# A change to a kernel

A Trainium2 kernel in raw Bass. Each change is traced through the code before it is run; then its result is given, and at the end why.

## The inputs

From the reference program:

~~~python
kernel_name = 'mk_sandwich_d1_jaxref_r2_826f98'
_drawn_inputs = setup_inputs
def setup_inputs(seed: int=0):
    np.random.seed(seed)
    _w = jnp.asarray
    def _L0_attn_setup():
        import math
        import jax, jax.numpy as jnp
        import numpy as np
        N_HEAD = 16
        STEP_DIM = 4
        def _make_mask(T):
            m = jnp.tril(jnp.ones((T, T), dtype=jnp.float32))
            cols = jnp.arange(T)
            keep_col = cols % STEP_DIM != STEP_DIM - 1
            return m * keep_col[None, :].astype(jnp.float32)
        key = jax.random.key(seed)
        ks = jax.random.split(key, 9)
        B, T, C = (2, 1024, 512)
        s = 1.0 / math.sqrt(C)
        return {'x': jax.random.normal(ks[0], (B, T, C), dtype=jnp.float32), 'Wq': jax.random.normal(ks[1], (C, C), dtype=jnp.float32) * s, 'bq': jnp.zeros((C,), dtype=jnp.float32), 'Wk': jax.random.normal(ks[2], (C, C), dtype=jnp.float32) * s, 'bk': jnp.zeros((C,), dtype=jnp.float32), 'Wv': jax.random.normal(ks[3], (C, C), dtype=jnp.float32) * s, 'bv': jnp.zeros((C,), dtype=jnp.float32), 'Wp': jax.random.normal(ks[4], (C, C), dtype=jnp.float32) * s, 'bp': jnp.zeros((C,), dtype=jnp.float32)}
    _L0_attn_in = _L0_attn_setup()
    def _L0_ffn_setup():
        import jax, jax.numpy as jnp
        import numpy as np
        NUM_OPS, B, T, D = (8, 8, 256, 512)
        key = jax.random.key(seed)
        k1, k2, k3, k4 = jax.random.split(key, 4)
        x = jax.random.normal(k1, (B, T, D), dtype=jnp.float32)
        W = jax.random.normal(k2, (NUM_OPS, D, D), dtype=jnp.float32) * 0.02
        b = jnp.zeros((NUM_OPS, D), dtype=jnp.float32)
        logits = 0.001 * jax.random.normal(k3, (NUM_OPS,), dtype=jnp.float32)
        u = jax.random.uniform(k4, (NUM_OPS,), dtype=jnp.float32, minval=1e-06, maxval=1.0 - 1e-06)
        return {'x': x, 'W': W, 'b': b, 'logits': logits, 'u': u}
    _L0_ffn_in = _L0_ffn_setup()
    _d = {'L0_attn_x': _L0_attn_in['x'], 'L0_attn_Wq': _L0_attn_in['Wq'], 'L0_attn_bq': _L0_attn_in['bq'], 'L0_attn_Wk': _L0_attn_in['Wk'], 'L0_attn_bk': _L0_attn_in['bk'], 'L0_attn_Wv': _L0_attn_in['Wv'], 'L0_attn_bv': _L0_attn_in['bv'], 'L0_attn_Wp': _L0_attn_in['Wp'], 'L0_attn_bp': _L0_attn_in['bp'], 'L0_ffn_W': _L0_ffn_in['W'], 'L0_ffn_b': _L0_ffn_in['b'], 'L0_ffn_logits': _L0_ffn_in['logits'], 'L0_ffn_u': _L0_ffn_in['u']}
    _x0 = _d['L0_attn_x']
    _d['L0_attn_x'] = jax.random.normal(jax.random.fold_in(jax.random.key(seed), 1), (4, 2048, 512), dtype=_x0.dtype)
    del _x0
    return _d
def setup_inputs(seed=0):
    import zlib
    import numpy as np
    out = dict(_drawn_inputs(seed))
    spreads = {'L0_attn_bq': (0.0, 0.1),
     'L0_attn_bk': (0.0, 0.1),
     'L0_attn_bv': (0.0, 0.1),
     'L0_attn_bp': (0.0, 0.1),
     'L0_ffn_b': (0.0, 0.1)}
    factors = {}
    for name, (base, spread) in spreads.items():
        noise = np.random.default_rng([zlib.crc32(name.encode()), seed]).standard_normal(out[name].shape)
        drawn = base * np.exp(spread * noise) if base else spread * noise
        out[name] = jnp.asarray(drawn.astype(out[name].dtype))
    for name, factor in factors.items():
        out[name] = (out[name] * factor).astype(out[name].dtype)
    return out
~~~

## The kernel

This version passes the check below. Parts that the changes do not touch are left out, as marked.

~~~python
import concourse.bass as bass
from concourse import mybir
from contextlib import ExitStack
def on_pe(j, sb):
    return sb >= 3 * j or sb % 3 == 1
def chunks(w):
    out, at = [], 0
    while w - at > 512:
        n = min(512, w - at - 96)
        out.append((at, n))
        at += n
    out.append((at, w - at))
    return out
def added(j):
    return [s for s in range(1, 3 * j) if not on_pe(j, s)]
def sum_blocks(j):
    return [s for s in range(j > 0, 3 * j + 1) if on_pe(j, s)] + (["acc"] if j else []) + [3 * j + 1, 3 * j + 2]
def p_blocks(NB, NJ):
    buf, first, before, held = {}, {}, {}, {}
    last, acc = 2, 0
    for u in range(NB * NJ):
        for g in range(4):
            new = [i for i in range(3) if i not in (acc, last)][0]
            ring = [last, acc]
            acc = first[u, g] = new
            for sb in range(3 * (u % NJ) + 3):
                last = acc if sb == 0 else ring[(sb - 1) % 2]
                buf[u, g, sb] = last
                if last in held:
                    before[u, g, sb] = held[last]
                held[last] = u, g, sb
    return buf, first, before
class Order:
    LAG = {"pe": 150, "act": 250, "dve": 220, "gp": 200, "sp": 2600, "hbm": 0}
    BANKS = 6
    MOST = {"psW": 2, "psM": 3, "psS": 4}
    TURNS = {"open": 1, "SC2": 1, "QKH": 2, "XP": 2, "XTF": 2, "MHL": 2, "MROW": 1,
             "XR": 3, "SC": 1}
    def __init__(self, NB, NJ):
        self.NJ, self.NU = NJ, NB * NJ
        self.P_WAS = p_blocks(NB, NJ)[2]
        self.steps, self.bank, self.emptier = {}, {}, {}
        self.startup()
        for u in range(self.NU):
            self.front(u)
            self.attend(u)
            self.finish(u)
        self.pe, self.act, self.dve, self.gp, self.sp, self.hbm = ([] for _ in range(6))
        self.run()
    def add(self, engine, rank, ns, name, needs=(), takes=()):
        self.steps[engine, *name] = (rank, ns, needs, takes)
    def startup(self):
        add = self.add
# ... lines 54 to 67 left out
        for n, at in enumerate((-89, -90, -40, -39, 0.1)):
            add("dve", at, 2250, ("wmax", n), [("hbm", "land", n), ("dve", "consts")])
        add("dve", -88, 200, ("bmax",), [("hbm", "land", "b"), ("dve", "consts")])
        for n, at in enumerate((-87, -38, 0.2)):
# ... lines 72 to 76 left out
        for n, at in ((1, -60), (0, -55)):
# ... lines 78 to 80 left out
        for n, at in ((2, -36), (3, 0.3), (4, 0.4)):
# ... lines 82 to 86 left out
        add("dve", 0.5, 3200, ("fold", 2), [("dve", "fold", 1), ("dve", "wlow", 3), ("dve", "wlow", 4), ("dve", "scales", 2)])
    def moments(self, k, u, r, rank, after):
        self.add("dve", rank, 1060, ("stats", k, u, r), after)
        self.add("gp", rank, 600, ("rstd", k, u, r), [("dve", "stats", k, u, r), ("dve", "consts")])
    def turn(self, k, u, r, rank, after, before=()):
        add = self.add
        add("dve", rank, 340, ("cast", k, u, r), after, [("XP", ("pe", "turn", k, u, r))])
        add("gp", rank, 1115, ("low", k, u, r), [("dve", "cast", k, u, r)])
        add("pe", rank, 600, ("turn", k, u, r), [("gp", "low", k, u, r), ("dve", "ident"), *before],
            [("psW", ("act", "unturn", k, u, r)), ("open", ("pe", "turn", k, u, r))])
    def project(self, job, rank, n, ns, needs):
        for kt in range(4):
            self.add("pe", rank, 3 * n / 2.4 + (220 if kt == 3 and job[0] in "pf" else 10), ("proj", job, kt),
                     [("pe", "proj", job, kt - 1)] if kt else needs,
                     [] if kt else [("psW", ("act", "evac", job)), ("open", ("pe", "proj", job, 3))])
        self.add("act", rank, ns, ("evac", job), [("pe", "proj", job, 3)],
                 [("SC2", ("gp", "rest", job))] if job[0] in "qk" else [])
    def front(self, u):
        add, NJ, j = self.add, self.NJ, u % self.NJ
        s = 4 * u
        used = [("pe", "proj", job, 3) for job in self.users(u - 1)] if u else []
        for r in range(4):
            at = s - 3.0 + 0.1 * r if u else -95 + r
            add("sp", s - 6 if u else -100 + r / 4, 650, ("load_x", u, r), [("gp", "low", 1, u - 1, r)] if u else [])
            self.moments(0, u, r, at - 1, [("sp", "load_x", u, r)])
            add("dve", at - 1, 455, ("norm", 0, u, r), [("gp", "rstd", 0, u, r)])
            self.turn(1, u, r, at, [("dve", "norm", 0, u, r)], used)
            add("act", at, 1050, ("unturn", 1, u, r), [("pe", "turn", 1, u, r)])
        turned = [("act", "unturn", 1, u, r) for r in range(4)]
        for mt in range(4):
            for which in "kq":
                job = (which, u, mt)
# ... lines 119 to 134 left out
    def users(u):
        return [(w, u, m) for w in "kq" for m in range(4)] + [("v", u, a) for a in range(3)]
    def attend(self, u):
        add, j = self.add, u % self.NJ
# ... lines 139 to 190 left out
    def last_use(self, u, g, sb, a):
        j = u % self.NJ
        if sb in sum_blocks(j):
            return "pe", "sum", u, g, sb
        return ("pe", "sum", u, g, "acc") if sb == 0 else ("gp", "add", u, g, sb, a)
    def finish(self, u):
        add, s = self.add, 4 * u + 4
        for r in range(4):
# ... lines 199 to 206 left out
            self.moments(2, u, r, at, [("gp", "add_x", u, r)])
            add("dve", at, 455, ("norm", 2, u, r), [("gp", "rstd", 2, u, r)])
            self.turn(2, u, r, at, [("dve", "norm", 2, u, r)])
            add("act", at, 905, ("unturn", 2, u, r), [("pe", "turn", 2, u, r)], [("XTF", ("pe", "proj", ("f", u, r), 3))])
            self.project(("f", u, r), at, 512, 590, [("act", "unturn", 2, u, r), ("dve", "wlow", 4), ("dve", "fold", 2)])
            self.moments(3, u, r, at, [("act", "evac", ("f", u, r))])
            add("dve", at, 455, ("norm", 3, u, r), [("gp", "rstd", 3, u, r)])
            add("gp", at, 1228, ("add_y", u, r), [("dve", "norm", 3, u, r)])
# ... lines 215 to 217 left out
        for key, (_, _, needs, _) in self.steps.items():
# ... lines 219 to 225 left out
        for key, n in left.items():
# ... lines 227 to 230 left out
        turns, through = {t: [] for t in self.TURNS}, {}
        held = [(None, None)] * self.BANKS
        def place(t):
            if sum(kind == t and until not in through for kind, until in held) == self.MOST[t]:
                return None
            empty = [(through.get(until, 0), b) for b, (_, until) in enumerate(held) if until is None or until in through]
            return min(empty)[1] if empty else None
        def can(t):
            if t in self.MOST:
                return place(t) is not None
            return len(turns[t]) < self.TURNS[t] or turns[t][-self.TURNS[t]] in through
# ... lines 242 to 282 left out
    def __init__(self, e):
        self.e, self.seen = e, {}
    def wait_ge(self, sem, value):
        if self.seen.get(sem.name, 0) < value:
            self.e.wait_ge(sem, value)
            self.seen[sem.name] = value
def sandwich_block(nc, x, Wq, bq, Wk, bk, Wv, bv, Wp, bp, Wf, bf, logits, uni, cf, cb, out):
    F32 = mybir.dt.float32
    F16 = mybir.dt.float16
# ... lines 292 to 294 left out
    ALU = mybir.AluOpType
    ACT = mybir.ActivationFunctionType
    AX = mybir.AxisListType
    RMAX = bass.bass_isa.ReduceOp.max
    NB, T, C = x.shape
    H, D = 16, 32
    NJ = T // 512
    NU = NB * NJ
    MW = 176
    T0 = (0, 168, 336)
    EPS = 1e-5
    XS = 256.0
    SM = float(2.0 ** 15)
    ctx = ExitStack()
    with ctx:
        def sb(name, shape, dt):
            return ctx.enter_context(nc.sbuf_tensor(name, shape, dt))
        WH = sb("WH", [128, 5, 4, 512], F16)
        WL = sb("WL", [128, 5, 4, 512], F16)
        KST = sb("KST", [128, H, 384 * NJ], F16)
        QST = sb("QST", [128, H, 512], F16)
        V = sb("V", [128, 3 * (NJ + 1), 512], F32)
        XB = sb("XB", [128, 4, 512], F32)
        XT = sb("XT", [128, 8, 512], F16)
        XTH, XTL = XT[:, 0:4, :], XT[:, 4:8, :]
        XP = sb("XP", [128, 2, 2, 512], F16)
        XF = sb("XF", [128, 2, 8, 128], F16)
        QKH = sb("QKH", [128, 2, 512], F16)
        QKL = sb("QKL", [128, 2, 512], F16)
        SC = sb("SC", [128, 3, 512], F32)
        RS = sb("RS", [128, 16], F32)
        P = sb("P", [128, 3, 4, 512], F32)
        OTH = sb("OTH", [128, 4, 512], F16)
        OTL = sb("OTL", [128, 4, 512], F16)
        YX = sb("YX", [128, 4, 512], F32)
        XR = sb("XR", [128, 3, 512], F32)
        R3 = sb("R3", [128, 2, 512], BF16)
        ONB = sb("ONB", [128, 128], BF16)
        RC = sb("RC", [128, 2], F32)
        IDF = V[:, 14, 256:384]
        ON8 = V[0:8, 14, 384:512]
        IDH = sb("IDH", [128, 128], F16)
        CB = sb("CB", [128, 128 + 512 + 3 * MW], BF16)
        ONES = sb("ONES", [128, 32], F32)
        MP = sb("MP", [128, NJ, 4, 4, 4], F32)
        MX = sb("MX", [128, 2, 4, 4], F32)
        MHL = sb("MHL", [128, 2, 4, 2, 4], F16)
        MROW = sb("MROW", [8, 512], F16)
        STA = sb("STA", [128, 4, 4, 6], F32)
        MV = sb("MV", [128, 4, 4, 2], F32)
        RR = sb("RR", [128, 4, 3, 4], F32)
        NHALF = sb("NHALF", [128, 1], F32)
        BIA = sb("BIA", [128, 3, 4], F32)
        BIS = sb("BIS", [128, 2, 4], F32)
        WM = sb("WM", [128, 8], F32)
        WMA = sb("WMA", [128, 8], F32)
        WX = sb("WX", [8, 1], F32)
        WD = sb("WD", [8, 8], F32)
        PW = sb("PW", [128, 8], F32)
        BD = sb("BD", [128, 3], F32)
        SW = sb("SW", [128, 8], F32)
        SS = sb("SS", [128, 3], F32)
        CO = sb("CO", [128, 8], F32)
        EX = sb("EX", [128, 2], F32)
        G8 = XR[0:1, 0, 0:80].rearrange("p (k n) -> p k n", n=8)
        GI = XR[0:1, 1, 0:8].bitcast(U32)
        g8 = lambda k: G8[0:1, k, :]
        IDB = CB[:, 0:128]
        MASKM = CB[:, 128:640]
        MASKT = [CB[:, 640 + MW * i:640 + MW * (i + 1)] for i in range(3)]
        stage = [P[:, 0, :, :], P[:, 1, :, :], P[:, 2, :, :], V[:, 3:7, :], V[:, 7:11, :]]
        BVB = V[:, 13, :].rearrange("p (k n) -> p k n", k=4)
        ROUND = V[0:65, 14, 0:256].bitcast(BF16)
        acc = ctx.enter_context(nc.psum_tensor("acc", [128, 6, 512], F32))
        psO = ctx.enter_context(nc.psum_tensor("psO", [128, 512], F32))
        psU = ctx.enter_context(nc.psum_tensor("psU", [128, 512], F32))
        order = Order(NB, NJ)
        def sem(name):
            return ctx.enter_context(nc.semaphore(name))
        p_x, p_w, p_m, p_qk, p_pv, p_u = (sem(n) for n in ("p_x", "p_w", "p_m", "p_qk", "p_pv", "p_u"))
        a_p, a_k, a_w, a_e, a_o, a_m, a_t, a_q, a_v, a_y = (
            sem(n) for n in ("a_p", "a_k", "a_w", "a_e", "a_o", "a_m", "a_t", "a_q", "a_v", "a_y"))
        v_p, v_c, v_w, v_f, v_ln, v_n, v_q, v_m, v_o = (
            sem(n) for n in ("v_p", "v_c", "v_w", "v_f", "v_ln", "v_n", "v_q", "v_m", "v_o"))
        g_ln, g_p, g_q, g_s, g_o, g_r = (sem(n) for n in ("g_ln", "g_p", "g_q", "g_s", "g_o", "g_r"))
# ... lines 380 to 382 left out
        d_x = [sem(f"d_x{r}") for r in range(4)]
        d_r = [sem(f"d_r{i}") for i in range(3)]
        d_o = [sem(f"d_o{i}") for i in range(3)]
        d_qk = {w: [sem(f"d_{w}{m}") for m in range(4)] for w in "qk"}
        d_m = [sem(f"d_m{g}") for g in range(4)]
        WMC = ((slice(0, 2), slice(2, 4), slice(0, 4)), (slice(4, 6), slice(6, 7), slice(4, 7)),
               (slice(7, 8), None, slice(7, 8)))
        READY, IDH_AT, FOLDED = 8, 9, 19
        BIAS = 9 * 16
        def counted(steps, signals):
            total, value = {}, {}
            for s in steps:
                name, n = signals(s)
                if n:
                    total[name] = total.get(name, 0) + n
                    value[s] = total[name]
            return value
        PE = counted(order.pe, lambda s: {
            "proj": ("w", int(s[0] == "proj" and s[2] == 3)), "turn": ("w", 1), "fold": ("w", 1), "allmax": ("x", 1), "allspread": ("x", 1), "peak": ("m", 1),
            "shift": ("m", 1), "score": ("qk", 1), "pv": ("pv", 1), "sum": ("u", 1)}[s[0]])
        AC = counted(order.act, lambda s: ({"q": ("q", 2), "k": ("q", 1), "v": ("v", 1), "p": ("y", 1),
                                            "f": ("y", 1)}[s[1][0]] if s[0] == "evac" else
                                           {"load_b": (None, 0), "choose": ("p", 4), "kconst": ("k", 1),
                                            "whigh": ("w", 4 if s[0] == "whigh" and s[1] < 2 else 1), "exp": ("e", 1),
                                            "out": ("o", 1), "ohigh": ("o", 1), "shift": ("m", 1),
                                            "unturn": ("t", 2 if s[0] == "unturn" and s[1] == 1 else 1)}[s[0]]))
        DV = counted(order.dve, lambda s: {
            "choose": ("p", 4 if s[-1] else 2), "consts": ("c", 8), "ident": ("c", 1), "wmax": ("p", 1), "bmax": ("p", 3),
            "allmax": ("p", 2), "scales": ("p", (16, 12, 6)[s[-1]] if s[0] == "scales" else 0), "wlow": ("w", 4 if s[0] == "wlow" and s[1] < 2 else 1),
            "fold": ("f", 17 if s[-1] == 2 else 1), "stats": ("ln", 4), "norm": ("n", 1), "cast": ("n", 1),
            "high": ("q", 1), "peak": ("m", 1), "peaks": ("m", 3), "invert": ("o", 3)}[s[0]])
        GP = counted(order.gp, lambda s: {
            "rstd": ("ln", 1), "low": ("p", 1), "rest": ("q", 1), "add": ("s", 1),
            "scale": ("o", 1), "olow": ("o", 1), "add_x": ("r", 1), "add_y": ("r", 1)}[s[0]])
        staged = max(DV[s] for s in (("wlow", 0, 3), ("wlow", 1, 3), ("wlow", 2)))
        q_job = [s[1] for s in order.dve if s[0] == "high"]
        q_slot = {s: n for n, s in enumerate(q_job)}
        t_job = [s[1:] for s in order.dve if s[0] == "cast"]
        t_slot = {x: n for n, x in enumerate(t_job)}
        f_slot = {x[1:]: n for n, x in enumerate(y for y in order.act if y[0] == "unturn" and y[1] == 2)}
        f_job = list(f_slot)
        p_buf, p_acc, p_prev = p_blocks(NB, NJ)
        def bank(*step):
            return acc[:, order.bank[step], :]
        def emptied(engine, *step):
            if engine == "dve":
                return {"peak": v_m, "fold": v_f, "allmax": v_p, "scales": v_p}[step[0]], DV[step]
            if step[0] == "evac":
                return {"q": a_q, "k": a_q, "v": a_v, "p": a_y, "f": a_y}[step[1][0]], AC[step]
            return {"exp": a_e, "shift": a_m, "unturn": a_t}[step[0]], AC[step]
        def scored(u, g):
            return max(PE["score", u, g, s_, a] for s_ in range(3 * (u % NJ) + 3) for a in range(4))
        def projected(u):
            return max(PE["proj", x, 3] for x in Order.users(u))
        def turned(u):
            return max(AC["unturn", 1, u, r] for r in range(4))
        def valued(u):
            return max(AC["evac", ("v", u, a)] for a in range(3))
        def exped(u, g, sb_):
            return max(AC["exp", u, g, sb_, a] for a in range(4))
        block = ctx.enter_context(nc.Block())
        @block.sync
        def _(e):
            sp = Lean(e)
            def rows(t, u, r):
                b, j = divmod(u, NJ)
                return t[b, 512 * j + 128 * r:512 * j + 128 * r + 128, :]
            for s in order.sp:
                kind = s[0]
                if kind == "load_x":
                    u, r = s[1:]
                    if u:
                        sp.wait_ge(g_p, GP["low", 1, u - 1, r])
                    e.dma_start(XB[:, r, :], rows(x, u, r)).then_inc(d_x[r], 16)
                elif kind == "load_w":
                    for n, w in ((1, Wk), (0, Wq), (2, Wv)):
                        e.dma_start(stage[n], w.rearrange("(k p) n -> p k n", p=128)).then_inc(d_w[n], 16)
# ... lines 460 to 462 left out
                elif kind == "load_e":
                    sp.wait_ge(v_p, DV["choose", 1])
                    i = e.value_load(GI[0:1, 0:1], min_val=0, max_val=7)
                    e.dma_start(stage[4], Wf[bass.ds(i, 1), :, :].rearrange("a (k p) n -> p (a k) n", p=128)
# ... lines 467 to 469 left out
                elif kind == "kcopy":
                    sp.wait_ge(a_k, 1)
                    for j in range(1, NJ):
                        e.dma_start(KST[96:98, :, 384 * j:384 * j + 384], KST[96:98, :, 0:384]).then_inc(d_k, 16)
# ... lines 474 to 500 left out
                elif kind == "store":
                    u, r = s[1:]
                    n = 4 * u + r
                    sp.wait_ge(g_r, GP["add_y", u, r])
                    e.dma_start(rows(out, u, r), XR[:, n % 3, :]).then_inc(d_o[n % 3], 16)
            for i in range(3):
                sp.wait_ge(d_o[i], 16 * len(range(i, 4 * NU, 3)))
            for g in range(4):
                sp.wait_ge(d_m[g], 32 * NU)
        @block.gpsimd
        def _(e):
            gp = Lean(e)
            for s in order.gp:
                kind = s[0]
                if kind == "rstd":
                    k, u, r = s[1:]
                    gp.wait_ge(v_c, READY)
                    gp.wait_ge(v_ln, DV["stats", k, u, r])
                    e.tensor_tensor(RR[:, k, 1, r:r + 1], RR[:, k, 0, r:r + 1], NHALF[:, :], ALU.pow).then_inc(g_ln, 1)
                elif kind == "low":
                    k, u, r = s[1:]
                    i = t_slot[k, u, r] % 2
                    gp.wait_ge(v_n, DV["cast", k, u, r])
                    src = XB[:, r, :] if k == 1 else XR[:, (4 * u + r) % 3, :]
                    e.tensor_tensor(XP[:, i, 1, :], src, XP[:, i, 0, :], ALU.subtract).then_inc(g_p, 1)
                elif kind == "rest":
                    job = s[1]
                    i, n = q_slot[job] % 2, 384 if job[0] == "k" else 512
                    gp.wait_ge(v_q, DV["high", job])
                    e.tensor_tensor(QKL[:, i, 0:n], SC[:, 2, 0:n], QKH[:, i, 0:n], ALU.subtract).then_inc(g_q, 1)
                elif kind == "add":
                    u, g, sb_, a = s[1:]
                    buf, acc = p_buf[u, g, sb_], p_acc[u, g]
                    gp.wait_ge(a_e, AC["exp", u, g, sb_, a])
                    gp.wait_ge(p_pv, PE["pv", u, g, 0])
                    at = added(u % NJ).index(sb_)
                    if at:
                        gp.wait_ge(g_s, GP["add", u, g, added(u % NJ)[at - 1], a])
                    e.tensor_tensor(P[:, acc, a, :], P[:, acc, a, :], P[:, buf, a, :], ALU.add).then_inc(g_s, 1)
                elif kind == "scale":
# ... lines 541 to 560 left out
        def _(e):
            ac = Lean(e)
            for s in order.act:
# ... lines 564 to 574 left out
                elif kind == "choose":
# ... lines 576 to 581 left out
                    ac.wait_ge(a_p, 3)
                    e.activation(G8[0:1, 6, 1:2], G8[0:1, 6, 0:1], ACT.Ln).then_inc(a_p, 1)
                elif kind == "kconst":
                    ac.wait_ge(v_c, READY)
                    e.activation(KST[96:98, :, 0:384],
                                 ONES[96:98, 0:1].rearrange("p (a n) -> p a n", a=1).broadcast_to([2, H, 384]),
                                 ACT.Copy, scale=SM).then_inc(a_k, 1)
                elif kind == "whigh":
                    n = s[1]
                    ac.wait_ge(v_p, DV["scales", (0, 0, 1, 1, 2)[n]] - (11, 11, 7, 7, 1)[n])
                    if n < 2:
                        c = slice(128 * s[2], 128 * s[2] + 128)
                        for k in range(4):
                            e.activation(WH[:, n, k, c].rearrange("p (d a) -> p a d", a=4),
                                         stage[n][:, k, c].rearrange("p (a d) -> p a d", a=4), ACT.Copy,
                                         scale=SW[:, n:n + 1]).then_inc(a_w, 1)
                    else:
                        e.activation(WH[:, n, :, :].rearrange("p k n -> p (k n)"), stage[n].rearrange("p k n -> p (k n)"),
                                     ACT.Copy, scale=SW[:, n:n + 1]).then_inc(a_w, 1)
                elif kind == "unturn":
                    k, u, r = s[1:]
                    job = ("turn", k, u, r)
                    half = bank(*job).bitcast(F16)
                    ac.wait_ge(p_w, PE[job])
                    if k == 2:
                        at = f_slot[k, u, r]
                        if at > 1:
                            ac.wait_ge(p_w, PE["proj", ("f", *f_job[at - 2][1:]), 3])
                        e.activation(XF[:, at % 2, :, :].rearrange("p k n -> p (k n)"), half, ACT.Copy).then_inc(a_t, 1)
                        continue
                    if u:
                        ac.wait_ge(p_w, projected(u - 1))
                    v4 = half.rearrange("p (k g f) -> p k g f", k=8, f=4)
                    v3 = XT[:, :, 96 * r:96 * r + 96].rearrange("p k (g f) -> p k g f", f=3)
                    v1 = XT[:, :, 384 + 32 * r:416 + 32 * r].rearrange("p k (g f) -> p k g f", f=1)
                    e.activation(v3, v4[:, :, :, 0:3], ACT.Copy).then_inc(a_t, 1)
                    e.activation(v1, v4[:, :, :, 3:4], ACT.Copy).then_inc(a_t, 1)
                elif kind == "evac":
                    job = s[1]
                    name, u, i = job
                    ps = bank("proj", job, 0)
                    ac.wait_ge(p_w, PE["proj", job, 3])
                    if name in "qk":
                        which, n = int(name == "k"), 384 if name == "k" else 512
                        at = q_slot[job]
                        if at:
                            ac.wait_ge(g_q, GP["rest", q_job[at - 1]])
                        if which:
                            e.activation(SC[:, 2, 0:n], ps[:, 0:n], ACT.Identity, bias=BIS[:, 1, i:i + 1],
                                         scale=CO[:, 1:2]).then_inc(a_q, 1)
                        else:
                            v4 = SC[:, 2, :].rearrange("p (g f) -> p g f", f=4)
                            e.activation(v4[:, :, 0:3], ps[:, 0:384].rearrange("p (g f) -> p g f", f=3), ACT.Identity,
                                         bias=BIS[:, 0, i:i + 1], scale=CO[:, 0:1]).then_inc(a_q, 1)
                            e.activation(v4[:, :, 3:4], ps[:, 384:512].rearrange("p (g f) -> p g f", f=1), ACT.Identity,
                                         bias=BIS[:, 0, i:i + 1], scale=CO[:, 0:1]).then_inc(a_q, 1)
# ... lines 638 to 690 left out
        def _(e):
            dv = Lean(e)
            def pow2(o, i):
                return e.tensor_scalar(o.bitcast(I32), i.bitcast(I32), 0x7F800000, None, ALU.bitwise_and, ALU.bypass)
            for s in order.dve:
# ... lines 696 to 708 left out
                elif kind == "choose" and s[1] == 0:
                    at = DV[s] - 2
                    dv.wait_ge(d_lg, 16)
                    e.max(g8(3), g8(0)).then_inc(v_p, 1)
                    dv.wait_ge(v_p, at + 1)
                    e.tensor_scalar(g8(4), g8(0), G8[0:1, 3, 0:1], None, ALU.subtract, ALU.bypass).then_inc(v_p, 1)
                elif kind == "choose":
                    at = DV[s] - 4
                    dv.wait_ge(a_p, 4)
                    e.tensor_scalar(g8(7), g8(4), G8[0:1, 6, 1:2], None, ALU.subtract, ALU.bypass).then_inc(v_p, 1)
                    dv.wait_ge(v_p, at + 1)
                    e.tensor_tensor(g8(7), g8(7), g8(2), ALU.subtract).then_inc(v_p, 1)
                    dv.wait_ge(v_p, at + 2)
                    e.max(g8(8), g8(7)).then_inc(v_p, 1)
                    dv.wait_ge(v_p, at + 3)
                    e.max_index(GI[0:1, :], g8(8), g8(7)).then_inc(v_p, 1)
                elif kind == "stats":
                    k, u, r = s[1:]
                    src = (XB[:, r, :], YX[:, r, :], YX[:, r, :], XR[:, (4 * u + r) % 3, :])[k]
                    scale = (XS, 1.0, XS, 1.0)[k]
                    if k == 0:
                        dv.wait_ge(d_x[r], 16 * (u + 1))
                    elif k == 1:
                        dv.wait_ge(a_y, AC["evac", ("p", u, r)])
                    elif k == 2:
                        dv.wait_ge(g_r, GP["add_x", u, r])
                    else:
                        dv.wait_ge(a_y, AC["evac", ("f", u, r)])
                    at = DV[s] - 4
                    e.bn_stats(STA[:, k, r, :], src).then_inc(v_ln, 1)
                    dv.wait_ge(v_ln, at + 1)
                    e.bn_aggr(MV[:, k, r, :], STA[:, k, r, :]).then_inc(v_ln, 1)
# ... lines 741 to 743 left out
                elif kind == "norm":
# ... lines 745 to 747 left out
                    i = (XB[:, r, :], YX[:, r, :], YX[:, r, :], xr)[k]
                    dv.wait_ge(g_ln, GP["rstd", k, u, r])
                    e.tensor_scalar(o, i, RR[:, k, 2, r:r + 1], RR[:, k, 1, r:r + 1], ALU.add, ALU.mult).then_inc(v_n, 1)
                elif kind == "cast":
                    k, u, r = s[1:]
                    at = t_slot[k, u, r]
                    dv.wait_ge(v_n, DV["norm", 0 if k == 1 else 2, u, r])
                    if at > 1:
                        dv.wait_ge(p_w, PE["turn", *t_job[at - 2]])
                    src = XB[:, r, :] if k == 1 else XR[:, (4 * u + r) % 3, :]
                    e.tensor_copy(XP[:, at % 2, 0, :], src).then_inc(v_n, 1)
                elif kind == "high":
                    job = s[1]
                    at, n = q_slot[job], 384 if job[0] == "k" else 512
                    dv.wait_ge(a_q, AC["evac", job])
                    if at > 1:
                        was, wu, wm = q_job[at - 2]
                        dv.wait_ge(d_qk[was][wm], 48 * (wu + 1))
                    e.tensor_copy(QKH[:, at % 2, 0:n], SC[:, 2, 0:n]).then_inc(v_q, 1)
                elif kind == "peak":
                    u, g, r, a, ci = s[1:]
                    j = u % NJ
                    c0, n = chunks(384 * j + 96 * (r + 1))[ci]
                    dv.wait_ge(p_m, PE[s])
                    if ci == len(chunks(384 * j + 96 * (r + 1))) - 1:
                        dv.wait_ge(d_cb, 16)
# ... lines 774 to 832 left out
                    e.tensor_scalar(WMA[:, all_], bank("allspread", s[1])[:, 0:all_.stop - all_.start], 1e-18, None, ALU.max, ALU.bypass).then_inc(v_p, 1)
# ... lines 834 to 877 left out
                elif kind == "wlow":
# ... lines 879 to 888 left out
                    else:
                        dv.wait_ge(a_w, AC["whigh", n])
                        e.scalar_tensor_tensor(out=WL[:, n, :, :].rearrange("p k n -> p (k n)"),
                                               in0=stage[n].rearrange("p k n -> p (k n)"), scalar=SW[:, n:n + 1],
                                               in1=WH[:, n, :, :].rearrange("p k n -> p (k n)"),
                                               op0=ALU.mult, op1=ALU.subtract).then_inc(v_w, 1)
                elif kind == "fold" and s[1] == 0:
                    dv.wait_ge(d_b, BIAS)
                    dv.wait_ge(v_c, IDH_AT)
                    e.tensor_copy(BVB, BIA[:, 2, :].rearrange("p (k o) -> p k o", o=1).broadcast_to([128, 4, 128])
                                  ).then_inc(v_f, 1)
                elif kind == "fold" and s[1] == 1:
                    dv.wait_ge(p_w, PE["fold",])
                    dv.wait_ge(d_bp, 16)
                    e.tensor_tensor(V[:, 11, :], V[:, 11, :], bank("fold"), ALU.add).then_inc(v_f, 1)
                elif kind == "fold":
                    dv.wait_ge(v_p, DV["scales", 1])
                    e.reciprocal(RC[:, :], CO[:, 3:5]).then_inc(v_f, 1)
                    at = 3
                    for n in range(2):
# ... lines 909 to 925 left out
        def _(e):
            pe = Lean(e)
            for s in order.pe:
                kind = s[0]
                if order.emptier.get(s):
                    pe.wait_ge(*emptied(*order.emptier[s]))
                if kind == "turn":
                    k, u, r = s[1:]
                    half = bank(*s).bitcast(F16)
                    pe.wait_ge(v_c, IDH_AT)
                    pe.wait_ge(g_p, GP["low", k, u, r])
                    i_ = t_slot[k, u, r] % 2
                    for l in range(2):
                        for kt in range(4):
                            i = e.transpose(half[:, 512 * l + 128 * kt:512 * l + 128 * kt + 128],
                                            XP[:, i_, l, 128 * kt:128 * kt + 128], IDH[:, :])
                    i.then_inc(p_w, 1)
                elif kind == "proj":
                    job, kt = s[1:]
                    name, u, i = job
                    c = slice(128 * i, 128 * i + 128)
# ... lines 947 to 959 left out
                    if kt == 0:
                        if name in "qkv":
                            pe.wait_ge(v_w, DV["wlow", 2] if name == "v" else DV["wlow", "qk".index(name), i])
                            pe.wait_ge(a_t, turned(u))
                        elif name == "p":
                            pe.wait_ge(g_o, max(GP["olow", u, g] for g in range(4)))
                            pe.wait_ge(v_w, DV["wlow", 3])
                        else:
                            pe.wait_ge(a_t, AC["unturn", 2, u, i])
                            pe.wait_ge(v_w, DV["wlow", 4])
                    lh, ll, rh, rl = ops
                    e.matmul(o, lh, rh, start=kt == 0, stop=False)
# ... lines 972 to 976 left out
                    if kt == 3:
                        i.then_inc(p_w, 1)
                elif kind == "allmax":
                    pe.wait_ge(v_c, IDH_AT)
                    pe.wait_ge(v_p, max([DV["wmax", n] for n in ((0, 1), (2, 3), (4,))[s[1]]] + [DV["bmax",]]))
                    c = WMC[s[1]][2]
                    e.matmul(bank(*s)[0:c.stop - c.start, 0:128], WM[:, c], IDF, start=True, stop=True).then_inc(p_x, 1)
                elif kind == "allspread":
                    pe.wait_ge(v_p, DV["allmax", s[1]])
                    n = WMC[s[1]][2].stop - WMC[s[1]][2].start
                    e.matmul(bank(*s)[:, 0:n], ON8[0:n, :], WD[0:n, 0:n], start=True, stop=True).then_inc(p_x, 1)
# ... lines 988 to 1056 left out
_INS = ['L0_attn_x', 'L0_attn_Wq', 'L0_attn_bq', 'L0_attn_Wk', 'L0_attn_bk', 'L0_attn_Wv', 'L0_attn_bv',
        'L0_attn_Wp', 'L0_attn_bp', 'L0_ffn_W', 'L0_ffn_b', 'L0_ffn_logits', 'L0_ffn_u']
def kernel(**inputs):
# ... lines 1060 to 1066 left out
    def give(name, a):
        arrays[f"in_{name}_dram"] = a
        args.append(nc.dram_tensor(f"in_{name}_dram", a.shape, _mybir.dt.from_np(a.dtype), kind="ExternalInput").ap())
    for name in _INS:
        give(name, _np.ascontiguousarray(inputs[name]))
    BIG = -1.0e38
    cb = _np.zeros((128, 128 + 512 + 3 * 176), _np.float32)
    cb[:, 0:128] = _np.eye(128)
    key = _np.arange(384)
# ... lines 1076 to 1083 left out
    args.append(nc.dram_tensor("out_0_dram", shape, _mybir.dt.float32, kind="ExternalOutput").ap())
# ... lines 1085 to 1088 left out
~~~

## The check

Each version is built for the chip and then run in the instruction-level simulator with its race detector on. The run must end, and the outputs must be finite and agree with the reference within bounds. A version can fail by a data race, a semaphore race, a deadlock, NaN or inf, wrong values, a read of memory that it has not written, or a refusal by the build. The simulator fills memory that was never written with NaN and refuses most reads of bytes that still belong to an earlier tile.

## Change 1, to the kernel above

~~~diff
--- before.py
+++ after.py
@@ -34,7 +34,7 @@
     LAG = {"pe": 150, "act": 250, "dve": 220, "gp": 200, "sp": 2600, "hbm": 0}
     BANKS = 6
     MOST = {"psW": 2, "psM": 3, "psS": 4}
-    TURNS = {"open": 1, "SC2": 1, "QKH": 2, "XP": 2, "XTF": 2, "MHL": 2, "MROW": 1,
+    TURNS = {"open": 1, "SC2": 1, "QKH": 2, "XP1": 1, "XP2": 1, "XTF": 2, "MHL": 2, "MROW": 1,
              "XR": 3, "SC": 1}
     def __init__(self, NB, NJ):
         self.NJ, self.NU = NJ, NB * NJ
@@ -90,10 +90,10 @@
         self.add("gp", rank, 600, ("rstd", k, u, r), [("dve", "stats", k, u, r), ("dve", "consts")])
     def turn(self, k, u, r, rank, after, before=()):
         add = self.add
-        add("dve", rank, 340, ("cast", k, u, r), after, [("XP", ("pe", "turn", k, u, r))])
+        add("dve", rank, 340, ("cast", k, u, r), after, [(f"XP{k}", ("sp", "turn", k, u, r))])
         add("gp", rank, 1115, ("low", k, u, r), [("dve", "cast", k, u, r)])
-        add("pe", rank, 600, ("turn", k, u, r), [("gp", "low", k, u, r), ("dve", "ident"), *before],
-            [("psW", ("act", "unturn", k, u, r)), ("open", ("pe", "turn", k, u, r))])
+        add("sp", rank, 1250, ("turn", k, u, r), [("gp", "low", k, u, r), *before],
+            [("XTF", ("pe", "proj", ("f", u, r), 3))] if k == 2 else [])
     def project(self, job, rank, n, ns, needs):
         for kt in range(4):
             self.add("pe", rank, 3 * n / 2.4 + (220 if kt == 3 and job[0] in "pf" else 10), ("proj", job, kt),
@@ -107,12 +107,11 @@
         used = [("pe", "proj", job, 3) for job in self.users(u - 1)] if u else []
         for r in range(4):
             at = s - 3.0 + 0.1 * r if u else -95 + r
-            add("sp", s - 6 if u else -100 + r / 4, 650, ("load_x", u, r), [("gp", "low", 1, u - 1, r)] if u else [])
+            add("sp", s - 6 if u else -100 + r / 4, (1100, 1600, 1100, 650)[r], ("load_x", u, r), [("gp", "low", 1, u - 1, r)] if u else [])
             self.moments(0, u, r, at - 1, [("sp", "load_x", u, r)])
             add("dve", at - 1, 455, ("norm", 0, u, r), [("gp", "rstd", 0, u, r)])
             self.turn(1, u, r, at, [("dve", "norm", 0, u, r)], used)
-            add("act", at, 1050, ("unturn", 1, u, r), [("pe", "turn", 1, u, r)])
-        turned = [("act", "unturn", 1, u, r) for r in range(4)]
+        turned = [("sp", "turn", 1, u, r) for r in range(4)]
         for mt in range(4):
             for which in "kq":
                 job = (which, u, mt)
@@ -207,8 +206,7 @@
             self.moments(2, u, r, at, [("gp", "add_x", u, r)])
             add("dve", at, 455, ("norm", 2, u, r), [("gp", "rstd", 2, u, r)])
             self.turn(2, u, r, at, [("dve", "norm", 2, u, r)])
-            add("act", at, 905, ("unturn", 2, u, r), [("pe", "turn", 2, u, r)], [("XTF", ("pe", "proj", ("f", u, r), 3))])
-            self.project(("f", u, r), at, 512, 590, [("act", "unturn", 2, u, r), ("dve", "wlow", 4), ("dve", "fold", 2)])
+            self.project(("f", u, r), at, 512, 590, [("sp", "turn", 2, u, r), ("dve", "wlow", 4), ("dve", "fold", 2)])
             self.moments(3, u, r, at, [("act", "evac", ("f", u, r))])
             add("dve", at, 455, ("norm", 3, u, r), [("gp", "rstd", 3, u, r)])
             add("gp", at, 1228, ("add_y", u, r), [("dve", "norm", 3, u, r)])
@@ -372,8 +370,8 @@
         def sem(name):
             return ctx.enter_context(nc.semaphore(name))
         p_x, p_w, p_m, p_qk, p_pv, p_u = (sem(n) for n in ("p_x", "p_w", "p_m", "p_qk", "p_pv", "p_u"))
-        a_p, a_k, a_w, a_e, a_o, a_m, a_t, a_q, a_v, a_y = (
-            sem(n) for n in ("a_p", "a_k", "a_w", "a_e", "a_o", "a_m", "a_t", "a_q", "a_v", "a_y"))
+        a_p, a_k, a_w, a_e, a_o, a_m, a_q, a_v, a_y = (
+            sem(n) for n in ("a_p", "a_k", "a_w", "a_e", "a_o", "a_m", "a_q", "a_v", "a_y"))
         v_p, v_c, v_w, v_f, v_ln, v_n, v_q, v_m, v_o = (
             sem(n) for n in ("v_p", "v_c", "v_w", "v_f", "v_ln", "v_n", "v_q", "v_m", "v_o"))
         g_ln, g_p, g_q, g_s, g_o, g_r = (sem(n) for n in ("g_ln", "g_p", "g_q", "g_s", "g_o", "g_r"))
@@ -385,6 +383,10 @@
         d_o = [sem(f"d_o{i}") for i in range(3)]
         d_qk = {w: [sem(f"d_{w}{m}") for m in range(4)] for w in "qk"}
         d_m = [sem(f"d_m{g}") for g in range(4)]
+        d_t = [sem(f"d_t{r}") for r in range(4)]
+        d_f = [sem(f"d_f{i}") for i in range(2)]
+        PARTS = (((0, 126, 0), (126, 2, 126)), ((0, 1, 128), (1, 126, 129), (127, 1, 255)),
+                 ((0, 2, 256), (2, 126, 258)), ((0, 128, None),))
         WMC = ((slice(0, 2), slice(2, 4), slice(0, 4)), (slice(4, 6), slice(6, 7), slice(4, 7)),
                (slice(7, 8), None, slice(7, 8)))
         READY, IDH_AT, FOLDED = 8, 9, 19
@@ -398,14 +400,13 @@
                     value[s] = total[name]
             return value
         PE = counted(order.pe, lambda s: {
-            "proj": ("w", int(s[0] == "proj" and s[2] == 3)), "turn": ("w", 1), "fold": ("w", 1), "allmax": ("x", 1), "allspread": ("x", 1), "peak": ("m", 1),
+            "proj": ("w", int(s[0] == "proj" and s[2] == 3)), "fold": ("w", 1), "allmax": ("x", 1), "allspread": ("x", 1), "peak": ("m", 1),
             "shift": ("m", 1), "score": ("qk", 1), "pv": ("pv", 1), "sum": ("u", 1)}[s[0]])
         AC = counted(order.act, lambda s: ({"q": ("q", 2), "k": ("q", 1), "v": ("v", 1), "p": ("y", 1),
                                             "f": ("y", 1)}[s[1][0]] if s[0] == "evac" else
                                            {"load_b": (None, 0), "choose": ("p", 4), "kconst": ("k", 1),
                                             "whigh": ("w", 4 if s[0] == "whigh" and s[1] < 2 else 1), "exp": ("e", 1),
-                                            "out": ("o", 1), "ohigh": ("o", 1), "shift": ("m", 1),
-                                            "unturn": ("t", 2 if s[0] == "unturn" and s[1] == 1 else 1)}[s[0]]))
+                                            "out": ("o", 1), "ohigh": ("o", 1), "shift": ("m", 1)}[s[0]]))
         DV = counted(order.dve, lambda s: {
             "choose": ("p", 4 if s[-1] else 2), "consts": ("c", 8), "ident": ("c", 1), "wmax": ("p", 1), "bmax": ("p", 3),
             "allmax": ("p", 2), "scales": ("p", (16, 12, 6)[s[-1]] if s[0] == "scales" else 0), "wlow": ("w", 4 if s[0] == "wlow" and s[1] < 2 else 1),
@@ -417,9 +418,9 @@
         staged = max(DV[s] for s in (("wlow", 0, 3), ("wlow", 1, 3), ("wlow", 2)))
         q_job = [s[1] for s in order.dve if s[0] == "high"]
         q_slot = {s: n for n, s in enumerate(q_job)}
-        t_job = [s[1:] for s in order.dve if s[0] == "cast"]
-        t_slot = {x: n for n, x in enumerate(t_job)}
-        f_slot = {x[1:]: n for n, x in enumerate(y for y in order.act if y[0] == "unturn" and y[1] == 2)}
+        t_job = {k: [s[1:] for s in order.dve if s[:2] == ("cast", k)] for k in (1, 2)}
+        t_slot = {x: n for k in (1, 2) for n, x in enumerate(t_job[k])}
+        f_slot = {x[1:]: n for n, x in enumerate(y for y in order.sp if y[0] == "turn" and y[1] == 2)}
         f_job = list(f_slot)
         p_buf, p_acc, p_prev = p_blocks(NB, NJ)
         def bank(*step):
@@ -429,13 +430,16 @@
                 return {"peak": v_m, "fold": v_f, "allmax": v_p, "scales": v_p}[step[0]], DV[step]
             if step[0] == "evac":
                 return {"q": a_q, "k": a_q, "v": a_v, "p": a_y, "f": a_y}[step[1][0]], AC[step]
-            return {"exp": a_e, "shift": a_m, "unturn": a_t}[step[0]], AC[step]
+            return {"exp": a_e, "shift": a_m}[step[0]], AC[step]
         def scored(u, g):
             return max(PE["score", u, g, s_, a] for s_ in range(3 * (u % NJ) + 3) for a in range(4))
         def projected(u):
             return max(PE["proj", x, 3] for x in Order.users(u))
-        def turned(u):
-            return max(AC["unturn", 1, u, r] for r in range(4))
+        def turned(k, u, r):
+            if k == 1:
+                return d_t[r], 16 * (u + 1)
+            n = f_slot[k, u, r]
+            return d_f[n % 2], 16 * (n // 2 + 1)
         def valued(u):
             return max(AC["evac", ("v", u, a)] for a in range(3))
         def exped(u, g, sb_):
@@ -453,7 +457,30 @@
                     u, r = s[1:]
                     if u:
                         sp.wait_ge(g_p, GP["low", 1, u - 1, r])
-                    e.dma_start(XB[:, r, :], rows(x, u, r)).then_inc(d_x[r], 16)
+                    b, j = divmod(u, NJ)
+                    by4 = x[b, 512 * j:512 * j + 512, :].rearrange("(g f) c -> g f c", f=4)
+                    for p, n, key in PARTS[r]:
+                        if key is None:
+                            src = by4[:, 3, :]
+                        elif n < 3:
+                            src = by4[key // 3, key % 3:key % 3 + n, :]
+                        else:
+                            src = by4[key // 3:key // 3 + n // 3, 0:3, :]
+                        e.dma_start(XB[p:p + n, r, :], src).then_inc(d_x[r], 16)
+                elif kind == "turn":
+                    k, u, r = s[1:]
+                    sp.wait_ge(g_p, GP["low", k, u, r])
+                    if k == 1:
+                        if u:
+                            sp.wait_ge(p_w, projected(u - 1))
+                        o = XT[:, :, 128 * r:128 * r + 128]
+                    else:
+                        n = f_slot[k, u, r]
+                        if n > 1:
+                            sp.wait_ge(p_w, PE["proj", ("f", *f_job[n - 2][1:]), 3])
+                        o = XF[:, n % 2, :, :]
+                    e.dma_start_transpose(o, XP[:, k - 1, :, :].rearrange("p l n -> p (l n)")
+                                          ).then_inc(turned(k, u, r)[0], 16)
                 elif kind == "load_w":
                     for n, w in ((1, Wk), (0, Wq), (2, Wv)):
                         e.dma_start(stage[n], w.rearrange("(k p) n -> p k n", p=128)).then_inc(d_w[n], 16)
@@ -519,7 +546,7 @@
                     e.tensor_tensor(RR[:, k, 1, r:r + 1], RR[:, k, 0, r:r + 1], NHALF[:, :], ALU.pow).then_inc(g_ln, 1)
                 elif kind == "low":
                     k, u, r = s[1:]
-                    i = t_slot[k, u, r] % 2
+                    i = k - 1
                     gp.wait_ge(v_n, DV["cast", k, u, r])
                     src = XB[:, r, :] if k == 1 else XR[:, (4 * u + r) % 3, :]
                     e.tensor_tensor(XP[:, i, 1, :], src, XP[:, i, 0, :], ALU.subtract).then_inc(g_p, 1)
@@ -598,24 +625,6 @@
                     else:
                         e.activation(WH[:, n, :, :].rearrange("p k n -> p (k n)"), stage[n].rearrange("p k n -> p (k n)"),
                                      ACT.Copy, scale=SW[:, n:n + 1]).then_inc(a_w, 1)
-                elif kind == "unturn":
-                    k, u, r = s[1:]
-                    job = ("turn", k, u, r)
-                    half = bank(*job).bitcast(F16)
-                    ac.wait_ge(p_w, PE[job])
-                    if k == 2:
-                        at = f_slot[k, u, r]
-                        if at > 1:
-                            ac.wait_ge(p_w, PE["proj", ("f", *f_job[at - 2][1:]), 3])
-                        e.activation(XF[:, at % 2, :, :].rearrange("p k n -> p (k n)"), half, ACT.Copy).then_inc(a_t, 1)
-                        continue
-                    if u:
-                        ac.wait_ge(p_w, projected(u - 1))
-                    v4 = half.rearrange("p (k g f) -> p k g f", k=8, f=4)
-                    v3 = XT[:, :, 96 * r:96 * r + 96].rearrange("p k (g f) -> p k g f", f=3)
-                    v1 = XT[:, :, 384 + 32 * r:416 + 32 * r].rearrange("p k (g f) -> p k g f", f=1)
-                    e.activation(v3, v4[:, :, :, 0:3], ACT.Copy).then_inc(a_t, 1)
-                    e.activation(v1, v4[:, :, :, 3:4], ACT.Copy).then_inc(a_t, 1)
                 elif kind == "evac":
                     job = s[1]
                     name, u, i = job
@@ -727,7 +736,7 @@
                     src = (XB[:, r, :], YX[:, r, :], YX[:, r, :], XR[:, (4 * u + r) % 3, :])[k]
                     scale = (XS, 1.0, XS, 1.0)[k]
                     if k == 0:
-                        dv.wait_ge(d_x[r], 16 * (u + 1))
+                        dv.wait_ge(d_x[r], 16 * len(PARTS[r]) * (u + 1))
                     elif k == 1:
                         dv.wait_ge(a_y, AC["evac", ("p", u, r)])
                     elif k == 2:
@@ -752,10 +761,10 @@
                     k, u, r = s[1:]
                     at = t_slot[k, u, r]
                     dv.wait_ge(v_n, DV["norm", 0 if k == 1 else 2, u, r])
-                    if at > 1:
-                        dv.wait_ge(p_w, PE["turn", *t_job[at - 2]])
+                    if at:
+                        dv.wait_ge(*turned(*t_job[k][at - 1]))
                     src = XB[:, r, :] if k == 1 else XR[:, (4 * u + r) % 3, :]
-                    e.tensor_copy(XP[:, at % 2, 0, :], src).then_inc(v_n, 1)
+                    e.tensor_copy(XP[:, k - 1, 0, :], src).then_inc(v_n, 1)
                 elif kind == "high":
                     job = s[1]
                     at, n = q_slot[job], 384 if job[0] == "k" else 512
@@ -902,7 +911,7 @@
                     dv.wait_ge(d_bp, 16)
                     e.tensor_tensor(V[:, 11, :], V[:, 11, :], bank("fold"), ALU.add).then_inc(v_f, 1)
                 elif kind == "fold":
-                    dv.wait_ge(v_p, DV["scales", 1])
+                    dv.wait_ge(v_p, max(DV["scales", n] for n in (1, 2)))
                     e.reciprocal(RC[:, :], CO[:, 3:5]).then_inc(v_f, 1)
                     at = 3
                     for n in range(2):
@@ -929,18 +938,7 @@
                 kind = s[0]
                 if order.emptier.get(s):
                     pe.wait_ge(*emptied(*order.emptier[s]))
-                if kind == "turn":
-                    k, u, r = s[1:]
-                    half = bank(*s).bitcast(F16)
-                    pe.wait_ge(v_c, IDH_AT)
-                    pe.wait_ge(g_p, GP["low", k, u, r])
-                    i_ = t_slot[k, u, r] % 2
-                    for l in range(2):
-                        for kt in range(4):
-                            i = e.transpose(half[:, 512 * l + 128 * kt:512 * l + 128 * kt + 128],
-                                            XP[:, i_, l, 128 * kt:128 * kt + 128], IDH[:, :])
-                    i.then_inc(p_w, 1)
-                elif kind == "proj":
+                if kind == "proj":
                     job, kt = s[1:]
                     name, u, i = job
                     c = slice(128 * i, 128 * i + 128)
@@ -960,12 +958,13 @@
                     if kt == 0:
                         if name in "qkv":
                             pe.wait_ge(v_w, DV["wlow", 2] if name == "v" else DV["wlow", "qk".index(name), i])
-                            pe.wait_ge(a_t, turned(u))
+                            for r in range(4):
+                                pe.wait_ge(*turned(1, u, r))
                         elif name == "p":
                             pe.wait_ge(g_o, max(GP["olow", u, g] for g in range(4)))
                             pe.wait_ge(v_w, DV["wlow", 3])
                         else:
-                            pe.wait_ge(a_t, AC["unturn", 2, u, i])
+                            pe.wait_ge(*turned(2, u, i))
                             pe.wait_ge(v_w, DV["wlow", 4])
                     lh, ll, rh, rl = ops
                     e.matmul(o, lh, rh, start=kt == 0, stop=False)
~~~

### Trace

1. Hunks in order:
   - `TURNS` splits "XP" (2) into "XP1" and "XP2" (1 each).
   - `Order.turn` moves the transpose step from "pe" to "sp" and drops its "psW" and "open" takes. For k=2 it takes "XTF".
   - `front` gives `load_x` new durations, drops `unturn` 1, and makes `turned` name the sp steps.
   - `finish` drops `unturn` 2, and the f projection needs the sp turn.
   - `a_t` goes. `d_t[4]`, `d_f[2]` and `PARTS` arrive.
   - `counted`, `t_job`, `t_slot`, `f_slot`, `emptied` and `turned` are rewritten.
   - Sync: `load_x` is split into permuted pieces, and a new `turn` issues `dma_start_transpose` into XT or XF.
   - `low` and `cast` index XP by k-1. The ACT `unturn` and PE `turn` bodies go.
   - `stats` waits for `16 * len(PARTS[r]) * (u + 1)`.
   - `fold` 2 waits for both scales steps, and `proj` waits on d_t or d_f.

2. Layout of XT. The old copies put token 128r+4g+f (f<3) at column 96r+3g+f, and token 128r+4g+3 at column 384+32r+g. With G=32r+g that is column 3G+f, and column 384+G for f=3. Now the permutation is in the load, and block r is transposed into columns 128r to 128r+127. So partition p of block r must hold key 128r+p.
   - r=0: `(0,126,0)` reads `by4[0:42,0:3]`, keys 0 to 125. `(126,2,126)` reads `by4[42,0:2]`, keys 126 and 127.
   - r=1: key 128 is `by4[42,2:3]`. Keys 129 to 254 are `by4[43:85,0:3]`. Key 255 is `by4[85,0:1]`.
   - r=2: keys 256 and 257 are `by4[85,1:3]`. Keys 258 to 383 are `by4[86:128,0:3]`.
   - r=3: `by4[:,3,:]`, 128 rows.

   Every partition is written once, and all 512 tokens appear once. The columns equal the old ones, so the `evac` code that puts q back through `v4[:, :, 0:3]` still fits.

3. Is the order of rows in XB seen by anyone else? The printed readers are `stats` 0, `norm` 0, `cast` 1 and `low` 1, all row-wise. `load_x` of u+1 waits only for `low` 1 of u, so the passing kernel already overwrites XB before later work. Lines 199-206, with the body of add_x, are left out. XR has its own d_r loads, and `norm` 0 works in the XB rows that `cast` reads, so raw x in XB is not what a residual would need.

4. Operand shapes. `XB[p:p+126, r, :]` is [126,512] while its source is [42,3,512]. The element counts agree (64512), and the last run is 512 contiguous floats on both sides. The SBUF side takes its partitions from dim 0 only, as required; the three-dim side is DRAM. Whether the builder insists on equal ranks is not settled by any printed line. This remains a residual H risk, not a finding.

5. Transpose operands. The source `XP[:, k-1, :, :]` flattens to [128,1024] F16. The destination is [128,8,128], so chunk 4l+kt lands at index 4l+kt. The old PE code wrote `512 * l + 128 * kt`, the same index. The Trainium skill's DMA page asks for HWDGE issue, a 2-byte dtype, an SBUF destination, a partition count in multiples of 16 and 32-byte alignment. The issuer is sync, the dtype F16, and the partitions 128. The XT offset is 256r bytes and the XF slot is 2048 bytes. These offsets are multiples of 32.

6. Could two transposing streams overlap? The same page warns that transposes on different streams silently corrupt each other. Both k=1 and k=2 go out on sync, one stream. No printed line issues one on ACT or GpSimd, and no remote writes are printed.

7. XP reuse. First cast of k=1: at=0, no wait, fresh buffer. Second: `dv.wait_ge(*turned(*t_job[k][at - 1]))`, for (1,0,0) d_t[0]>=16. Full completion means the source has been read. `low` writes XP[:,k-1,1] after v_n of its own cast, so it follows the same wait. Last k=1 cast, u=15: it waits for its predecessor's d_t value of 16 times (u+1). For k=2, d_f[n%2] >= 16*(n//2+1). Separate halves per k make the mixed DVE order harmless.

8. Semaphore counting.
   - d_t[r] gets one DMA per u. The turn of u+1 follows that u+1's `low`, which follows a cast that waited for the preceding turn in list order; the projection of u has waited for all four and `projected(u)` gates the next. So no two DMAs of one d_t are in flight together.
   - d_f: n=2 shares d_f[0] with n=0. The sync wait `PE["proj", ("f", *f_job[n - 2][1:]), 3]` follows PE's wait for d_f[0]>=16, so d_f[0] then belongs to one DMA at a time. n=63 needs d_f[1]>=512.
   - d_x[r] takes 2, 3, 2 or 1 DMAs per u. For u=0 r=1 the wait is 48, the total of all three. The next three wait for `low` of this u, which is after `stats`. Partial fills cannot reach the value.

9. XT and XF overwrite. The k=1 turn waits for `projected(u - 1)`, the maximum over k, q and v projections. PE reads XT after waiting for all four d_t at 16(u+1). XF slot n%2 waits for the f projection n-2. Both RAW and WAR directions have a wait.

10. Removed waits. ACT formerly waited for the k=2 turn, which ordered it after DVE and GP reads of XR. Now PE's f projection waits for d_f, whose DMA was issued after g_p of `low`. ACT's f evac waits for p_w, so the chain remains. PE's `IDH_AT` wait went with `turn`; `allmax` keeps its own, and the PE fold body is left out.

11. Deadlock on the in-order sync queue. Its new runtime waits are `low`, `projected(u-1)` and projection n-2. The schedule has them as need, `*before` and "XTF" 2. The cast wait is "XP1"/"XP2" with 1, until the sp turn. Every printed new wait has an edge in the schedule that made the order, so no cycle arises from them. `run` is partly left out, but the visible `can` treats takes generically.

12. Stale names. Printed uses of a_t, `PE["turn"]` and `AC["unturn"]` are all gone. `emptied` loses "unturn", and on ACT psW is now emptied by evac alone, since no turn takes it. `f_slot` reads order.sp, where k=2 turns are added. `counted` lambdas no longer meet turn on PE. Left-out lines could hold a stray name; none is shown.

13. Changed schedule. `fold` 2 reads `CO[:, 3:5]`, and its wait is now the maximum over scales 1 and 2, so either DVE order is covered. "fold" 2 already needs ("dve","scales",2), so DVE does not wait on a later step of its own.

14. Weighing. No printed line yields a race, a short count or a wrong column. The riskiest new access is the asynchronous read of XP by the transpose; the cast's wait for `turned` closes it. What remains is operand acceptance of the unequal-rank load and the three-dim transpose destination, and unseen lines. The forecast is a pass.

Verdict before the run: it passes the check (chance of passing: 77 in 100).

### Result

The version passed the check. It also gave the right result on a Trainium2 chip.

## Why change 1 passed

A near version failed with a data race:

~~~text
RaceCondition: Single-core race (core 0)
READ(CO) without proper synchronization with prior op WRITE(CO) which is DVE instruction #144, but this READ is only synchronized with DVE instructions through #143.
Prior Instruction I-11503 : DVE TensorScalarPtr wait:S[v_p]>=53 out=[dt.float32@CO_set+4:[[8, 128], [1, 1]]] in=[dt.float32@CO_set+4:[[8, 128], [1, 1]], 0.00390625] op0=AluOpType.mult reverse0=False op1=AluOpType.bypass reverse1=False apply_transpose=False is_tensor_scalar_addr=False is_scalar_tensor_tensor=False is_tensor_tensor_scan=False negate_second_output=False  update:S[v_p]++1
[cut]
~~~

From that version to this one:

~~~diff
--- before.py
+++ after.py
@@ -912,5 +912,5 @@
                     e.tensor_tensor(V[:, 11, :], V[:, 11, :], bank("fold"), ALU.add).then_inc(v_f, 1)
                 elif kind == "fold":
-                    dv.wait_ge(v_p, DV["scales", 1])
+                    dv.wait_ge(v_p, max(DV["scales", n] for n in (1, 2)))
                     e.reciprocal(RC[:, :], CO[:, 3:5]).then_inc(v_f, 1)
                     at = 3
~~~

The easiest place to break is `e.reciprocal(RC[:, :], CO[:, 3:5])` in `fold` 2, because the change reshapes the schedule that fixes the order of the DVE steps. `max(DV["scales", n] for n in (1, 2))` keeps it right.

The DVE increments of `v_p` add up to 54: `wmax` 5, `bmax` 3, `choose` 2+4, three `allmax` 6, and `scales` 16+12+6. In the near version the named write, at `CO_set+4`, waits for `v_p` at 53, so it supplies the 54th. It is likely the end of `scales` 2, whose six increments leave `DV["scales", 1]` at 48 or less.

Waiting for that lower number orders nothing after it. Nor does `wlow` 4 help: it waits for `whigh` 4, which waits only for `DV["scales", 2]` less 1, that is 53. So the read is covered through #143 and the write is #144.

Program order does not close the gap. The Trainium skill's VectorE page says that DRAIN does not make a same-engine read after a write safe.

The kernel before the change had the single wait. What protected it there was likely another wait on DVE between that write and the read; the schedule lines that would show this are left out.

The trace in hindsight. Step 13 decided the point that the near version got wrong: it noted that the maximum covers either order of `scales` 1 and 2. It did not count the increments to 54, and step 14 named the cast's wait for `turned` as the closing line instead.

Recounted and right: the `PARTS` keys in step 2, 64512 elements in step 4, the offsets in step 5, and 48 and 512 in step 8.

The result settles step 4's doubt about unequal ranks: the build accepted those loads and the transpose destination. It also settles step 12's doubt about a stray name.

Steps 3, 11 and 12 rested partly on left-out lines: add_x and the output of `norm`, `run`, and unseen uses.

To carry over. When a change reshapes a computed schedule, check each counted semaphore wait against every writer of the bytes read, on the same engine too: a wait for one step's count covers another step only while that other step comes earlier.
